# A change to a kernel

A Trainium2 kernel in raw Bass. Each change is traced through the code before it is run; then its result is given, and at the end why.

## The inputs

The reference program's inputs, by name, type and shape:

~~~text
x: float32 [3125, 256]
src: int32 [50000]
dst: int32 [50000]
edge_attr_128: float32 [50000, 128]
edge_weight: float32 [50000]
L0_gnn_W0: float32 [512, 406]
L0_gnn_b0: float32 [406]
L0_gnn_W1: float32 [406, 323]
L0_gnn_b1: float32 [323]
L0_gnn_W2: float32 [323, 256]
L0_gnn_b2: float32 [256]
L0_gnn_Wg: float32 [128, 256]
L1_gnn_W: float32 [4, 256, 64]
L1_gnn_a_src: float32 [4, 64, 1]
L1_gnn_a_dst: float32 [4, 64, 1]
~~~

## The kernel

This version passes the check below. Parts that the changes do not touch are left out, as marked.

~~~python
import numpy as np
import concourse.bass as bass
from concourse import mybir
from concourse.alu_op_type import AluOpType as ALU
from contextlib import ExitStack
P = 128
BLOCKS_PER_GROUP = 4
TABLES = 2
Y_RING = 16
SUM_LAG = 3
NEG_SLOPE = 0.2
LN_EPS = 1e-5
DENOM_EPS = 1e-10
LOWEST = -3.0e38
def build_program(nc, xT, x, src_cols, dst_cols, src_row, dst_row, eT, w_cols,
                  W0, b0, W1, b1, W2, b2, Wg, Wcat, WcatT, a_src, a_dst, out):
    f32, f32r, bf16, i32 = mybir.dt.float32, mybir.dt.float32r, mybir.dt.bfloat16, mybir.dt.int32
    ACT, AX = mybir.ActivationFunctionType, mybir.AxisListType
    D, N = xT.shape
    E = src_row.shape[0]
    H0, H1, OUT = W0.shape[1], W1.shape[1], W2.shape[1]
    HEADS, HD = a_src.shape[0], a_src.shape[1]
    DK = D // P
    NT = -(-N // P)
    NB = -(-E // P)
    NG = -(-NB // BLOCKS_PER_GROUP)
    GE = BLOCKS_PER_GROUP * P
    HE, HW = GE // 2, P // 2
# ... lines 29 to 34 stand in the diff
    KS = S1[2] + R1
    C1 = F1 + 1
    C2 = -(-H1 // P)
# ... lines 38 to 44 left out
    assert C2 == 3 and 0 < R2 and 2 * R2 <= Q and R2 + 2 <= Q
    AW = OUT + 2
    BW = OUT + HEADS
# ... lines 48 to 50 left out
    TQ = NT * HEADS
    ZERO_ROW = NG * P
    ACC0 = ZERO_ROW + P
    HROWS = ACC0 + TR
    assert D % P == 0 and N + P <= TR and TQ <= P and HEADS == 4
    assert 0 < R1 <= 32 and NG <= P and Y_RING % TABLES == 0
    def rows_of_tile(t):
        return min(P, N - t * P)
    def rows_of_block(b):
        return min(P, E - b * P)
    def blocks_of_group(g):
        return range(g * BLOCKS_PER_GROUP, min((g + 1) * BLOCKS_PER_GROUP, NB))
    def blocks_of_pair(q):
        return range(2 * q, min(2 * q + 2, NB))
    def pairs_of_group(g):
# ... lines 66 to 71 stand in the diff
        return P if c < F1 else R1
    def k2(m):
        return min(K2, H1 - m * K2)
    def same_rows(blocks):
        full = [b for b in blocks if rows_of_block(b) == P]
        return [r for r in (full, [b for b in blocks if rows_of_block(b) < P]) if r]
    ctx = ExitStack()
    with ctx:
        def sb(name, shape, dt=f32, scope=ctx):
            return scope.enter_context(nc.sbuf_tensor(name, shape, dt))
# ... lines 82 to 86 left out
        HT = nc.dram_tensor("HT", [N, BW], f32).ap()
        DT = nc.dram_tensor("DT", [N, HEADS], f32).ap()
        RD = nc.dram_tensor("RD", [1, E], bf16).ap()
        RL = nc.dram_tensor("RL", [1, E], bf16).ap()
        accA = [nc.dram_tensor(f"accA{k}", [TR, AW], f32).ap() for k in range(TABLES)]
        HB = nc.dram_tensor("HB", [HROWS, BW], f32).ap()
        ident = sb("ident", [P, P])
        ident_r = sb("ident_r", [P, P], f32r)
        lower = sb("lower", [P, P])
        ones = sb("ones", [P, P])
        iota_row = sb("iota_row", [P, P])
        p_i = sb("p_i", [P, 1], i32)
        p_f = sb("p_f", [P, 1])
# ... lines 100 to 102 left out
        dst_f = sb("dst_f", [P, NB])
# ... lines 104 to 185 left out
        sc, s1, s2 = ExitStack(), ExitStack(), ExitStack()
# ... lines 187 to 189 left out
        cden = sb("cden", [P, NT, HEADS], f32, sc)
        stats = sb("stats", [P, NT, 6], f32, sc)
        part_i = sb("part_i", [P, 2, NG], i32, sc)
        part_f = sb("part_f", [P, 2, NG], f32, sc)
        win_tile = sb("win_tile", [P, NG], f32, sc)
        keep = sb("keep", [P, NG], f32, sc)
        steps = sb("steps", [P, 2, NG], f32, sc)
        worst = sb("worst", [P, 3], f32, sc)
        outside = sb("outside", [1, 1], i32, sc)
        in_tile = sb("in_tile", [P, NG, NT], bf16, sc)
        reached = sb("reached", [P, NT, NG], bf16, sc)
        n_f = sb("n_f", [P, NT], f32, sc)
        base_f = sb("base_f", [P, 1], f32, sc)
        passed = sb("passed", [P, NT], f32, sc)
        there = sb("there", [P, NT], f32, sc)
        row_f = sb("row_f", [P, NT], f32, sc)
        row_i = sb("row_i", [P, NT], i32, sc)
        node = sb("node", [P, NT, HEADS], f32, sc)
        ADC = 14
        picked = sb("picked", [P, ADC, HEADS, NT], f32, sc)
        ad_w = sb("ad_w", [P, NG, HEADS], f32, sc)
# ... lines 211 to 220 stand in the diff
        scale = sb("scale", [P, NT], f32, sc)
        Wc = sb("Wc", [P, DK, OUT + 2 * HEADS], f32, sc)
        TSR = 2
# ... lines 224 to 226 left out
        WcT = sb("WcT", [P, DK, OUT], f32, s1)
        ablk = sb("ablk", [P, DK, 2 * HEADS], f32, s1)
        hst = sb("hst", [P, 4, BW], f32, s1)
# ... lines 230 to 245 stand in the diff
        top_all = sb("top_all", [P, 1], f32, s2)
        neg_top = sb("neg_top", [P, 1], f32, s2)
        ad_u = sb("ad_u", [P, HEADS], f32, s2)
        eq_lowb = sb("eq_lowb", [P, P], f32, s2)
        dup_u = sb("dup_u", [P, 1], f32, s2)
        dst_u = sb("dst_u", [P, P], i32, s2)
        trash_u = sb("trash_u", [P, 1], f32, s2)
        to_u = sb("to_u", [P, 1], i32, s2)
        s2.close()
# ... lines 255 to 276 left out
        x1T_u = sb("x1T_u", [P, DK, P], f32, su)
        hst_u = sb("hst_u", [P, BW], f32, su)
        su.close()
# ... lines 280 to 292 stand in the diff
        s_ldx = [sem(f"s_ldx{i}") for i in range(4)]
        s_ldi = sem("s_ldi")
        s_ldg = sem("s_ldg")
# ... lines 296 to 364 left out
        s_rem = [sem(f"s_rem{i}") for i in range(2)]
        s_adw = sem("s_adw")
        s_hot = sem("s_hot")
        s_ad = sem("s_ad")
        s_sc = sem("s_sc")
        s_topc = sem("s_topc")
        s_sp = sem("s_sp")
        s_mg = sem("s_mg")
        s_nm = sem("s_nm")
        s_drop = sem("s_drop")
        s_ex = sem("s_ex")
        s_hg = [sem(f"s_hg{i}") for i in range(HGR)]
        s_win = sem("s_win")
        s_xb = sem("s_xb")
        s_S = sem("s_S")
        s_dk = sem("s_dk")
        s_carry = sem("s_carry")
        s_hd = [sem(f"s_hd{i}") for i in range(HISTR)]
        s_st = sem("s_st")
        s_fin = [sem(f"s_fin{i}") for i in range(NC)]
        s_factor = sem("s_factor")
# ... lines 386 to 399 left out
        whole = E // GE
        GROUP_ROWS = [r for r in ((0, whole // 16 * 16, GE), (whole // 16 * 16, whole, GE), (whole, NG, E % GE))
                      if r[0] < r[1] and r[2]]
        RDS = 2 * len(GROUP_ROWS)
        PARTS = 4
        tiles_per_part = -(-NT // PARTS)
# ... lines 406 to 412 stand in the diff
            n = rows_of_tile(t)
            return [r for r in ((0, n // 16 * 16), (n // 16 * 16, n)) if r[0] < r[1]]
        def stores(ring, slot):
            return 16 * sum(len(pieces(t)) for t in range(slot, NT, ring))
        def group_arrivals(ring, g):
            return 16 * sum(len(blocks_of_group(i)) for i in range(g % ring, g + 1, ring))
# ... lines 419 to 441 left out
        def wait_windows_stored(eng):
            for k in range(HISTR):
                eng.wait_ge(s_hd[k], ring_total(HISTR, k, NG))
# ... lines 445 to 450 left out
        def _(dve):
# ... lines 452 to 522 left out
                const(dve.tensor_copy(rem_b[0:rows, a:e], rem_i[0:rows, a:e]), "rem")
# ... lines 524 to 551 left out
            def window_hot(g):
# ... lines 553 to 556 left out
                dve.tensor_scalar(hot1[:, g % TWR, 0:n], rel[:, g % RLR, 0:n], half_f[:, :], None,
                                  ALU.is_equal).then_inc(s_hot1, 1)
# ... lines 559 to 575 left out
            def multiply(q):
# ... lines 577 to 581 left out
                dve.tensor_tensor(mf[0:n, q % 2, 0:k, :].rearrange("p i d -> p (i d)"), P2[0:n, 0:k * OUT],
                                  gate[0:n, q % 2, 0:k, :].rearrange("p i d -> p (i d)"), ALU.mult).then_inc(s_mul, 1)
# ... lines 584 to 587 left out
            def equality(g, i):
                dve.wait_ge(s_bc[g % 2], 16 * (g // 2 + 1))
                for b in blocks_of_group(g)[2 * i:2 * i + 2]:
                    n, j = rows_of_block(b), b % BLOCKS_PER_GROUP
                    same = bcast_i[0:n, g % 2, j * P:j * P + n]
# ... lines 593 to 598 left out
                    dve.scalar_tensor_tensor(eq_low[0:n, b % 2, 0:n], same, src_f[0:n, b:b + 1], lower[0:n, 0:n],
                                             ALU.is_equal, ALU.mult, accum_out=dup[0:n, b:b + 1]).then_inc(s_dup, 1)
            def table_rows(g):
                dve.wait_ge(s_dup, blocks_of_group(g)[-1] + 1)
# ... lines 603 to 661 left out
            def mean_residual(c):
# ... lines 663 to 666 left out
                dve.tensor_tensor(rows[:, 0], rows[:, 0], rows[:, 1], ALU.add).then_inc(s_sum, 1)
# ... lines 668 to 673 left out
                for j, t in enumerate(tiles):
                    n = rows_of_tile(t)
                    dve.scalar_tensor_tensor(xn[0:n, t, :], rows[0:n, 0, j, 0:OUT], cinv[0:n, t, 0:1],
                                             xn[0:n, t, :], ALU.mult, ALU.add).then_inc(s_res, 1)
# ... lines 678 to 701 left out
            const(dve.tensor_tensor(keep[:, 1:NG], win_tile[:, 1:NG], win_tile[:, 0:NG - 1], ALU.is_equal), "keep")
            const(dve.tensor_tensor(in_tile[:, :, :], win_tile[:, :].unsqueeze(2).to_broadcast([P, NG, NT]),
                                    tile_row[:, :].unsqueeze(1).to_broadcast([P, NG, NT]), ALU.is_equal))
            const(dve.tensor_tensor(steps[:, 0, :], low_all[:, 1, :], low, ALU.subtract))
            const(dve.scalar_tensor_tensor(steps[:, 0, :], low_all[:, 4, :], float(P // HW), steps[:, 0, :], ALU.mult, ALU.max))
            const(dve.tensor_tensor(steps[:, 1, 1:NG], low[:, 0:NG - 1], low[:, 1:NG], ALU.subtract))
            const(dve.tensor_reduce(worst[:, 0:1], steps[:, 0, :], AX.X, ALU.max))
            const(dve.tensor_reduce(worst[:, 1:2], steps[:, 1, 1:NG], AX.X, ALU.max))
            const(dve.scalar_tensor_tensor(worst[:, 2:3], worst[:, 1:2], float(P), worst[:, 0:1], ALU.mult, ALU.max))
            const(dve.tensor_scalar(outside[:, :], worst[0:1, 2:3], float(P), None, ALU.is_ge), "outside")
            const(dve.memset(neg_m[:, 0:1], -LOWEST), "no maximum")
            if rows_of_block(NB - 1) < P:
                const(dve.memset(score[:, NB - 1, :], LOWEST))
            dve.wait_ge(s_hc, NT)
            const(dve.tensor_copy(iota_p, iota_row[:, :]))
            const(dve.tensor_copy(node_p, node[:, :, :]))
            def window_scores(k):
                v = slice(k * ADC, (k + 1) * ADC)
                const(dve.tensor_tensor(picked[:, :, :, :],
                                        node_p.rearrange("p t h -> p h t").unsqueeze(1).to_broadcast([P, ADC, HEADS, NT]),
                                        in_tile[:, v, :].unsqueeze(2).to_broadcast([P, ADC, HEADS, NT]), ALU.mult))
                const(dve.tensor_reduce(ad_w[:, v, :], picked[:, :, :, :], AX.X, ALU.add))
                const(dve.tensor_copy(ad_p[:, 0, v, :], ad_w[:, v, :]))
# ... lines 725 to 815 stand in the diff
                const(dve.tensor_tensor(reached[:, :, :], low.unsqueeze(1).to_broadcast([P, NT, NG]),
                                        n_f[:, :].unsqueeze(2).to_broadcast([P, NT, NG]), ALU.is_le))
                const(dve.tensor_reduce(passed[:, :], reached[:, :, :], AX.X, ALU.add))
                const(dve.tensor_scalar(there[:, 0:1], passed[:, 0:1], 0.0, None, ALU.is_gt))
                const(dve.tensor_tensor(there[:, 1:NT], passed[:, 1:NT], passed[:, 0:NT - 1], ALU.is_gt))
                const(dve.tensor_scalar(row_f[:, :], passed[:, :], float(P), base_f[:, :], ALU.mult, ALU.add))
                const(dve.tensor_tensor(row_f[:, :], row_f[:, :], there[:, :], ALU.mult))
                const(dve.tensor_scalar(row_i[:, :], row_f[:, :], float(ZERO_ROW), None, ALU.add), "rows")
# ... lines 824 to 844 stand in the diff
                                    ALU.mult))
            const(dve.tensor_reduce(scale[:, :], chosen[:, :, :], AX.X, ALU.add), "scale")
            b2 = [0]
            def step(ins, name=None):
                b2[0] += 1
                ins.then_inc(s_b2, 1)
                dve.wait_ge(s_b2, b2[0])
# ... lines 852 to 858 stand in the diff
                dve.wait_ge(s_ht[2], stores(4, 2))
                dve.wait_ge(s_ht[3], stores(4, 3))
                dve.wait_ge(s_st, 32)
                wait_windows_stored(dve)
                step(dve.tensor_copy(srcf_u[:, :], src_c[:, :]), "enter")
                step(dve.tensor_scalar(srct_u[:, :], srcf_u[:, :], trash[:, :], None, ALU.subtract))
                step(dve.memset(m_u[:, OUT:OUT + 1], 1.0))
                step(dve.memset(m_u[:, OUT + 1:AW], 0.0))
                step(dve.memset(h2_u[k2(C2 - 1) // 32 * 32:K2, C2 - 1, :], 1.0), "ones")
                for b in range(NB):
                    n = rows_of_block(b)
                    dve.wait_ge(s_vg, 32 * (b + 1))
                    step(dve.tensor_tensor(GA_u[0:n, :], GA_u[0:n, :], GB_u[0:n, 0:H0], ALU.add))
                    step(dve.tensor_tensor(GA_u[0:n, :], GA_u[0:n, :], GB_u[0:n, H0:2 * H0], ALU.add), ("rows", b))
                    dve.wait_ge(s_vl, 32 * (b + 1))
                    step(dve.tensor_scalar(eq_u[0:n, 0:n], src_u[0:n, 0:n], srcf_u[0:n, b:b + 1], None, ALU.is_equal))
                    step(dve.scalar_tensor_tensor(eql_u[0:n, 0:n], src_u[0:n, 0:n], srcf_u[0:n, b:b + 1], lower[0:n, 0:n],
                                                  ALU.is_equal, ALU.mult, accum_out=dupa_u[0:n, :]), ("equality", b))
                    step(dve.scalar_tensor_tensor(tof_u[0:n, :], dupa_u[0:n, :], 0.0, srct_u[0:n, b:b + 1],
                                                  ALU.is_equal, ALU.mult))
# ... lines 879 to 901 left out
                for b in range(NB):
                    n = rows_of_block(b)
                    dve.wait_ge(s_vg, 32 * (NB + b + 1))
                    step(dve.tensor_tensor(score[0:n, b, :], Hg[0:n, 0, OUT:BW], ad_u[0:n, :], ALU.add), ("score", b))
                runs = same_rows(range(NB))
                for run in runs:
                    n, b, k = rows_of_block(run[0]), run[0], len(run)
                    v = score[0:n, b:b + k, :]
                    step(dve.scalar_tensor_tensor(v, v, NEG_SLOPE, v, ALU.mult, ALU.max))
                for run in runs:
                    n, b, k = rows_of_block(run[0]), run[0], len(run)
                    v = score[0:n, b:b + k, :]
                    step(dve.tensor_tensor(v, v, w_c[0:n, b:b + k].unsqueeze(2).to_broadcast([n, k, HEADS]), ALU.mult))
                step(dve.tensor_reduce(top[:, :], score[:, :, :].rearrange("p b h -> p (b h)"), AX.X, ALU.max), "top")
                dve.wait_ge(s_top, 1)
                step(dve.tensor_scalar(neg_top[:, :], top_all[:, :], -1.0, None, ALU.mult), "neg")
                dve.wait_ge(s_vact, VACT1 + 1)
                for b in range(NB):
                    n = rows_of_block(b)
                    dve.wait_ge(s_vl, 32 * NB + 16 * NT + 16 * (b + 1))
                    if b >= 1:
# ... lines 923 to 929 stand in the diff
                    step(dve.scalar_tensor_tensor(to_f[0:n, 1:2], dup_u[0:n, :], 0.0, to_f[0:n, 0:1],
# ... lines 931 to 938 stand in the diff
                v = slice(t0, t0 + k)
                dve.wait_ge(s_fin[c], 16 * k)
                wide = scale[:, v].unsqueeze(2).to_broadcast([P, k, HEADS])
                dve.tensor_tensor(cden[:, v, :], fin[:, v, OUT:BW], wide, ALU.mult).then_inc(s_den, 1)
                dve.wait_ge(s_den, 3 * c + 1)
                dve.tensor_scalar(cden[:, v, :], cden[:, v, :], DENOM_EPS, None, ALU.add).then_inc(s_den, 1)
# ... lines 945 to 947 left out
                factors = bank[6 + c % 2][:, 0:k * HEADS].rearrange("p (t h) -> p t h", h=HEADS)
                dve.tensor_tensor(factors, cinv[:, v, :], wide, ALU.mult).then_inc(s_den, 1)
                dve.wait_ge(s_den, 3 * c + 3)
                def attended(j):
                    return bank[3 * (c % 2) + j // 2][:, j % 2 * OUT:(j % 2 + 1) * OUT]
                for j in range(0, k, 2):
                    m = min(2, k - j)
                    last = weigh(bank[3 * (c % 2) + j // 2][:, 0:m * OUT].rearrange("p (t d) -> p t d", d=OUT),
# ... lines 956 to 958 left out
                for j, t in enumerate(tiles):
                    n = rows_of_tile(t)
                    dve.tensor_tensor(xn[0:n, t, :], xn[0:n, t, :], attended(j)[0:n], ALU.add).then_inc(s_res, 1)
# ... lines 962 to 968 left out
        def _(sp):
            sp.dma_start(W0f[:, :, :], W0.rearrange("(k p) n -> p k n", p=P)).then_inc(s_w0, 16)
            for i in range(PARTS):
                sp.dma_start(xTf[:, :, part_cols(i)],
                             xT[:, part_cols(i)].rearrange("(k p) n -> p k n", p=P)).then_inc(s_ldx[i], 16)
                if i == 0:
                    sp.dma_start(b0b[:, :], b0.partition_broadcast(P)).then_inc(s_b0, 16)
# ... lines 976 to 997 left out
            sp.wait_ge(s_dc, DC["rem"])
# ... lines 999 to 1031 left out
            for g in range(NG):
# ... lines 1033 to 1038 left out
                sp.dma_start(ef[:, g % 2, 0:n], eT[:, g * GE:g * GE + n]).then_inc(s_e[g % 2], 16)
                if g >= 2:
                    sp.wait_ge(s_dup, g * BLOCKS_PER_GROUP - BLOCKS_PER_GROUP)
                sp.dma_start(bcast_i[:, g % 2, 0:n],
                             src_row[g * GE:g * GE + n].partition_broadcast(P)).then_inc(s_bc[g % 2], 16)
# ... lines 1044 to 1059 left out
            for h in range(HEADS):
                k, r = divmod(h * HD, P)
                sp.dma_start(ablk[r:r + HD, k, h:h + 1], a_src[h, :, :]).then_inc(s_ldc, 16)
                sp.dma_start(ablk[r:r + HD, k, HEADS + h:HEADS + h + 1], a_dst[h, :, :]).then_inc(s_ldc, 16)
# ... lines 1064 to 1067 left out
                for r, e in pieces(t):
                    sp.dma_start(HT[t * P + r:t * P + e, :], hst[r:e, t % 4, :]).then_inc(s_ht[t % 4], 16)
            sp.wait_ge(s_hc, NT)
# ... lines 1071 to 1089 stand in the diff
                    sp.dma_start(W1u[0:k1(c), c, :], W1[c * P:c * P + k1(c), :]).then_inc(s_vw, 16)
                for m in range(C2):
                    sp.dma_start(W2u[0:k2(m), m, :], W2[m * K2:m * K2 + k2(m), :]).then_inc(s_vw, 16)
# ... lines 1093 to 1102 left out
                for b in range(NB):
# ... lines 1104 to 1108 left out
                    sp.dma_start(src_u[:, 0:n], src_row[b * P:b * P + n].partition_broadcast(P)).then_inc(s_vl, 16)
# ... lines 1110 to 1121 left out
                for b in range(NB):
# ... lines 1123 to 1125 left out
                    sp.dma_start(dst_u[:, 0:n], dst_row[b * P:b * P + n].partition_broadcast(P)).then_inc(s_vl, 16)
# ... lines 1127 to 1135 left out
        def _(pool):
# ... lines 1137 to 1177 left out
            for g in range(NG):
                if g >= HGR:
                    pool.wait_ge(s_xb, g - HGR + 1)
# ... lines 1181 to 1185 left out
            with if_outside(pool):
# ... lines 1187 to 1207 left out
                for b in range(NB):
                    n = rows_of_block(b)
                    if b >= 1:
                        pool.wait_ge(s_b2, B2[("score", b - 1)])
# ... lines 1212 to 1217 left out
                for b in range(NB):
                    n = rows_of_block(b)
                    if b >= 1:
                        pool.wait_ge(s_b2, B2[("weighed", b - 1)])
# ... lines 1222 to 1226 left out
                    add_to_table(HB, to_u[0:n, :], hist[0:n, 0, :]).then_inc(s_vs, 16)
# ... lines 1228 to 1233 left out
        def _(pe):
# ... lines 1235 to 1263 left out
            def first_hidden(g, c):
                u, e = C1 * g + c, edges_of_group(g)
                if c == 0:
                    pe.wait_ge(s_ga[g % GAR], group_arrivals(GAR, g))
# ... lines 1268 to 1337 left out
            for s in range(-1, NG + 2):
                if s == 0:
                    pe.wait_ge(s_n0l, NT)
                    pe.wait_ge(s_dc, DC["ones"])
# ... lines 1342 to 1362 left out
            pe.wait_ge(s_ldc, 16 * (2 + 2 * HEADS))
# ... lines 1364 to 1369 left out
            def x1_transposes(t):
# ... lines 1371 to 1374 left out
                for k in range(DK):
                    last = pe.transpose(bank[4 + t % 4][:, k * P:k * P + n], xn[0:n, t, k * P:(k + 1) * P],
                                        ident[0:n, 0:n])
                last.then_inc(s_x1t, 1)
            def node_products(t):
# ... lines 1380 to 1383 left out
                for k in range(DK):
                    last = pe.matmul(bank[t % 4][0:n, 0:OUT + 2 * HEADS], x1T[:, t % XTR, k, 0:n], Wc[:, k, :],
                                     start=k == 0, stop=k == DK - 1)
                last.then_inc(s_H, 1)
            for t in range(NT + 2):
                if t < NT:
# ... lines 1390 to 1430 stand in the diff
                for b in range(NB):
                    n = rows_of_block(b)
                    pe.wait_ge(s_b2, B2[("rows", b)])
                    for c in range(C1):
                        last = pe.transpose(bank[0][0:k1(c), c * P:c * P + n], GA_u[0:n, c * P:c * P + k1(c)], ident[0:n, 0:n])
                    last.then_inc(s_vpe, 1)
                    pe.wait_ge(s_vact, VACT * b + 1)
                    for m in range(C2):
                        for c in range(C1):
                            last = pe.matmul(bank[1 + m][0:k2(m), 0:n], W1u[0:k1(c), c, m * K2:m * K2 + k2(m)],
# ... lines 1441 to 1444 left out
                    for m in range(C2):
                        k = k2(m) + (m == C2 - 1)
                        pe.matmul(bank[4][0:n, 0:OUT], h2_u[0:k, m, 0:n], W2u[0:k, m, :], start=m == 0, stop=m == C2 - 1)
                    pe.matmul(bank[5][0:n, 0:OUT], e_u[:, 0:n], Wgu[:, :], start=True, stop=True).then_inc(s_vpe, 1)
                    pe.wait_ge(s_b2, B2[("gated", b)])
                    pe.matmul(bank[6][0:n, 0:AW], eq_u[0:n, 0:n], m_u[0:n, :], start=True, stop=True).then_inc(s_vpe, 1)
                for t in range(NT):
                    n = rows_of_tile(t)
                    pe.wait_ge(s_vact, VACT * NB + 4 * t + 2)
                    for k in range(DK):
                        last = pe.transpose(bank[0][:, k * P:k * P + n], xn[0:n, t, k * P:(k + 1) * P], ident[0:n, 0:n])
                    last.then_inc(s_vpe, 1)
                    pe.wait_ge(s_vact, VACT * NB + 4 * t + 3)
                    for k in range(DK):
                        last = pe.matmul(bank[1][0:n, 0:OUT + 2 * HEADS], x1T_u[:, k, 0:n], Wc[:, k, :],
                                         start=k == 0, stop=k == DK - 1)
                    last.then_inc(s_vpe, 1)
                for b in range(NB):
                    n = rows_of_block(b)
# ... lines 1464 to 1470 stand in the diff
            act.wait_ge(s_H, t + 1)
            if t >= 4:
                act.wait_ge(s_ht[t % 4], 16 * (t // 4))
            copy(node[0:n, t, :], bank[t % 4][0:n, BW:BW + HEADS])
            copy(hst[0:n, t % 4, :], bank[t % 4][0:n, 0:BW]).then_inc(s_hc, 1)
        @block.scalar
        def _(act):
# ... lines 1478 to 1524 left out
            def tanh2(g, m):
# ... lines 1526 to 1529 left out
                act.activation(h2f[:, m, 0:n], PL1[u % 2][:, 0:n], ACT.Tanh, bias=b1c[:, m:m + 1]).then_inc(s_tanh2, 1)
# ... lines 1531 to 1562 left out
            act.wait_ge(s_dc, DC["ones"])
# ... lines 1564 to 1589 left out
            copy(Wc[:, :, OUT:OUT + 2 * HEADS],
                 bank[0][:, 0:DK * 8].rearrange("p (i c) -> p i c", c=8)).then_inc(s_wac, 1)
            act.wait_ge(s_dc, DC["node clear"])
            def deviations(c, u):
# ... lines 1594 to 1596 left out
                act.activation(std[:, v], mv[:, v, 1], ACT.Sqrt, bias=eps[:, :]).then_inc(s_std, 1)
            def normalise(c, u):
                act.wait_ge(s_shift, u + 1)
                for t in tiles_of_chunk(c):
                    n = rows_of_tile(t)
                    act.activation(xn[0:n, t, :], xn[0:n, t, :], ACT.Identity, bias=shift[0:n, t:t + 1],
                                   scale=rstd[0:n, t:t + 1]).then_inc(s_x1, 1)
            deviations(0, 0)
            for t in range(NT):
# ... lines 1606 to 1613 left out
                copy(x1T[:, t % XTR, :, 0:n],
                     bank[4 + t % 4][:, 0:DK * P].rearrange("p (k r) -> p k r", r=P)[:, :, 0:n]).then_inc(s_x1c, 1)
                if t >= 2:
                    rows_copy(act, copy, t - 2)
# ... lines 1618 to 1639 stand in the diff
                for b in range(NB):
                    n = rows_of_block(b)
                    act.wait_ge(s_vpe, VPE * b + 1)
                    act.activation(h1_u[:, 0:F1, 0:n], bank[0][:, 0:F1 * P].rearrange("p (c e) -> p c e", e=P)[:, :, 0:n],
                                   ACT.Tanh)
                    act.activation(h1_u[0:R1, F1, 0:n], bank[0][0:R1, F1 * P:F1 * P + n], ACT.Tanh).then_inc(s_vact, 1)
                    act.wait_ge(s_vpe, VPE * b + 2)
                    for m in range(C2):
                        last = act.activation(h2_u[0:k2(m), m, 0:n], bank[1 + m][0:k2(m), 0:n], ACT.Tanh,
                                              bias=b1u[0:k2(m), m:m + 1])
# ... lines 1650 to 1653 left out
                    copy(gate_u[0:n, :], bank[5][0:n, 0:OUT]).then_inc(s_vact, 1)
# ... lines 1655 to 1657 left out
                    copy(sum_u[0:n, :], bank[6][0:n, 0:AW]).then_inc(s_vact, 1)
                for t in range(NT):
                    n = rows_of_tile(t)
                    act.wait_ge(s_b2, B2[("moments", t)])
                    act.activation(std[:, t:t + 1], mv[:, t:t + 1, 1], ACT.Sqrt, bias=eps[:, :]).then_inc(s_vact, 1)
                    act.wait_ge(s_b2, B2[("shift", t)])
                    act.activation(xn[0:n, t, :], xn[0:n, t, :], ACT.Identity, bias=shift[0:n, t:t + 1],
                                   scale=rstd[0:n, t:t + 1]).then_inc(s_vact, 1)
                    act.wait_ge(s_vpe, VPE * NB + 2 * t + 1)
                    copy(x1T_u[:, :, 0:n], bank[0][:, 0:DK * P].rearrange("p (k r) -> p k r", r=P)[:, :, 0:n]).then_inc(s_vact, 1)
# ... lines 1668 to 1671 left out
                    copy(hst_u[0:n, :], bank[1][0:n, 0:BW]).then_inc(s_vact, 1)
                act.wait_ge(s_b2, B2["neg"])
                act.activation(score[:, :, :], score[:, :, :], ACT.Exp, bias=neg_top[:, :]).then_inc(s_vact, 1)
                for b in range(NB):
# ... lines 1676 to 1679 left out
                    copy(hist[0:n, 0, 0:BW], bank[0][0:n, 0:BW]).then_inc(s_vact, 1)
# ... lines 1681 to 1713 left out
~~~

## The check

Each version is built for the chip and then run in the instruction-level simulator with its race detector on. The run must end, and the outputs must be finite and agree with the reference within bounds. A version can fail by a data race, a semaphore race, a deadlock, NaN or inf, wrong values, a read of memory that it has not written, or a refusal by the build. The simulator fills memory that was never written with NaN and refuses most reads of bytes that still belong to an earlier tile. The race detector takes semaphore waits and drains, with what follows from them, as order. Queue order serves between TensorE's matmuls and transposes, except in the row-tile case below; on another engine it does not order a compute instruction's write after an earlier compute instruction's read, whatever the distance. It also counts as data races, when nothing orders them, two engines on one PSUM bank and 32-partition quadrant, reads included; two matmuls from different row tiles of one tiling mode into one bank and quadrant; and two Pool instructions in which different Q7 cores both read or both write the same 16 partitions, the cores being counted from each operand's start partition. A wait on an engine's compute instruction covers its earlier compute instructions. Most reads of SBUF or PSUM bytes last written under another tensor's name are refused, padding included.

## Change 1, to the kernel above

~~~diff
--- before.py
+++ after.py
@@ -29,6 +29,7 @@
     rest = E % GE
     assert rest == 0 or rest > HE
     NPAIR = -(-NB // 2)
+    NQ = NG // 2
     F1 = H0 // P
     R1 = H0 - F1 * P
     S1 = (0, 32, 64)
@@ -66,6 +67,8 @@
         return range(2 * g, min(2 * g + 2, NPAIR))
     def pairs(g):
         return list(pairs_of_group(g)) if 0 <= g < NG else []
+    def blocks_of_window_pair(q):
+        return [b for g in (2 * q, 2 * q + 1) for b in blocks_of_group(g)]
     def edges_of_group(g):
         return min(GE, E - g * GE)
     def k1(c):
@@ -211,10 +214,10 @@
         ad_rest = sb("ad_rest", [P, ADC, HEADS], f32, sc)
         ad_p = sb("ad_p", [P, 3, NG, HEADS], bf16, sc)
         score = sb("score", [P, NB, HEADS], f32, sc)
-        top_c = sb("top_c", [P, NG], f32, sc)
-        neg_m = sb("neg_m", [P, NG + 1], f32, sc)
-        drop = sb("drop", [P, NG], f32, sc)
-        drop_k = sb("drop_k", [P, NG], f32, sc)
+        top_c = sb("top_c", [P, NQ], f32, sc)
+        neg_m = sb("neg_m", [P, NQ + 1], f32, sc)
+        drop = sb("drop", [P, NQ], f32, sc)
+        drop_k = sb("drop_k", [P, NQ], f32, sc)
         last_g = sb("last_g", [P, NT, NG], bf16, sc)
         factor = sb("factor", [P, NG], f32, sc)
         chosen = sb("chosen", [P, NT, NG], f32, sc)
@@ -230,16 +233,14 @@
         s1.close()
         HGR = 12
         Hg = sb("Hg", [P, HGR * BLOCKS_PER_GROUP, BW], f32, sc)
-        REMG = 2
-        rem = sb("rem", [P, 2, REMG * GE], bf16, s2)
-        HOTR = 4
-        hot = sb("hot", [P, HOTR, GE], bf16, s2)
-        XBR = 3
-        xb = sb("xb", [P, XBR, BLOCKS_PER_GROUP, BW], f32, s2)
-        in_window = sb("in_window", [P, XBR, BLOCKS_PER_GROUP, P], f32, s2)
+        rem = sb("rem", [P, 2, 2 * GE], bf16, s2)
+        hot = sb("hot", [P, 2, 2 * GE], bf16, s2)
+        XBR = 4
+        xb = sb("xb", [P, XBR * BLOCKS_PER_GROUP, BW], f32, s2)
+        in_window = sb("in_window", [P, XBR * BLOCKS_PER_GROUP, P], f32, s2)
         diag = sb("diag", [P, 2, P], f32, s2)
         top_g = sb("top_g", [P, 2], f32, s2)
-        HISTR = 8
+        HISTR = 6
         hist = sb("hist", [P, HISTR, BW], f32, s2)
         fin = sb("fin", [P, NT, BW], f32, s2)
         top = sb("top", [P, 1], f32, s2)
@@ -280,13 +281,13 @@
         sc.close()
         bank = [ctx.enter_context(nc.psum_tensor(f"bank{i}", [P, 512], f32)) for i in range(8)]
         PT, PL1, PG, P2, PY = bank[0:2], bank[2:4], bank[4], bank[5], bank[6:8]
-        PAD, PTOP, PS = bank[0:2], bank[2:4], bank[4:8]
+        PAD, PTOP, PS = bank[0], bank[1], bank[5:8]
         def bank_n0(u):
             return bank[(u + 6) % 8]
-        iota_p, node_p = bank[2][:, P:2 * P], bank[3][:, P:P + NT * HEADS].rearrange("p (t h) -> p t h", h=HEADS)
-        GH = BLOCKS_PER_GROUP * HEADS
-        def weight_p(g):
-            return bank[2][:, 2 * P + g % XBR * GH:2 * P + (g % XBR + 1) * GH].rearrange("p (k h) -> p k h", h=HEADS)
+        iota_p, node_p = bank[2][:, 0:P], bank[2][:, P:P + NT * HEADS].rearrange("p (t h) -> p t h", h=HEADS)
+        QH = 2 * BLOCKS_PER_GROUP * HEADS
+        def weight_p(q):
+            return bank[3 + q % 2][:, 0:QH].rearrange("p (k h) -> p k h", h=HEADS)
         s_const = sem("s_const")
         s_dc = sem("s_dc")
         s_ldw = sem("s_ldw")
@@ -406,7 +407,7 @@
         part_of_tile = [t // tiles_per_part for t in range(NT)]
         def part_cols(i):
             return slice(i * tiles_per_part * P, min((i + 1) * tiles_per_part * P, N))
-        assert NG % REMG == 0 and NG % ADC == 0 and HGR > 3
+        assert NG % 2 == 0 and NG % ADC == 0 and ADC % 2 == 0 and HGR > 6 and HGR % 2 == 0
         def ring_total(ring, slot, n):
             return 16 * len([i for i in range(n) if i % ring == slot])
         def pieces(t):
@@ -725,91 +726,94 @@
                 const(dve.tensor_tensor(ad_rest[:, :, :], ad_w[:, v, :], ad_p[:, 0, v, :], ALU.subtract))
                 const(dve.tensor_copy(ad_p[:, 1, v, :], ad_rest[:, :, :]))
                 dve.tensor_tensor(ad_p[:, 2, v, :], ad_rest[:, :, :], ad_p[:, 1, v, :], ALU.subtract).then_inc(s_adw, 1)
-            def one_hot(g):
-                n, load = edges_of_group(g), g // REMG
-                if g % REMG == 0:
-                    dve.wait_ge(s_rem[load % 2], 16 * (load // 2 + 1))
-                if g >= HOTR:
-                    dve.wait_ge(s_ad, g - HOTR + 1)
-                a = (g % REMG) * GE
-                dve.tensor_scalar(hot[:, g % HOTR, 0:n], rem[:, load % 2, a:a + n], p_f[:, :], None,
-                                  ALU.is_equal).then_inc(s_hot, 1)
-            def window_rows(g):
-                if g >= XBR:
-                    dve.wait_ge(s_S, g - XBR + 1)
-                for run in same_rows(blocks_of_group(g)):
+            def one_hot(q):
+                n = edges_of_group(2 * q) + edges_of_group(2 * q + 1)
+                dve.wait_ge(s_rem[q % 2], 16 * (q // 2 + 1))
+                if q >= 2:
+                    dve.wait_ge(s_ad, q - 1)
+                dve.tensor_scalar(hot[:, q % 2, 0:n], rem[:, q % 2, 0:n], p_f[:, :], None, ALU.is_equal).then_inc(s_hot, 1)
+            def window_rows(q):
+                if q >= 2:
+                    dve.wait_ge(s_S, 2 * (q - 1))
+                for run in same_rows(blocks_of_window_pair(q)):
                     n, b, k = rows_of_block(run[0]), run[0], len(run)
-                    j = b % BLOCKS_PER_GROUP
-                    last = dve.tensor_tensor(in_window[0:n, g % XBR, j:j + k, :],
+                    j = b % (XBR * BLOCKS_PER_GROUP)
+                    last = dve.tensor_tensor(in_window[0:n, j:j + k, :],
                                              iota_p[0:n].unsqueeze(1).to_broadcast([n, k, P]),
                                              rem_c[0:n, b:b + k].unsqueeze(2).to_broadcast([n, k, P]), ALU.is_equal)
                 last.then_inc(s_win, 1)
-            def edge_scores(g):
-                blocks = blocks_of_group(g)
+            def edge_scores(q):
+                blocks = blocks_of_window_pair(q)
                 runs = same_rows(blocks)
-                dve.wait_ge(s_hg[g % HGR], group_arrivals(HGR, g))
-                dve.wait_ge(s_ad, g + 1)
+                dve.wait_ge(s_hg[2 * q % HGR], group_arrivals(HGR, 2 * q))
+                dve.wait_ge(s_hg[(2 * q + 1) % HGR], group_arrivals(HGR, 2 * q + 1))
+                dve.wait_ge(s_ad, q + 1)
                 for run in runs:
                     n, b, k = rows_of_block(run[0]), run[0], len(run)
-                    j, r = b % BLOCKS_PER_GROUP, b % (HGR * BLOCKS_PER_GROUP)
+                    j, r = b - blocks[0], b % (HGR * BLOCKS_PER_GROUP)
                     last = dve.tensor_tensor(
                         score[0:n, b:b + k, :], Hg[0:n, r:r + k, OUT:BW],
-                        PAD[g % 2][0:n, j * HEADS:(j + k) * HEADS].rearrange("p (k h) -> p k h", h=HEADS), ALU.add)
+                        PAD[0:n, j * HEADS:(j + k) * HEADS].rearrange("p (k h) -> p k h", h=HEADS), ALU.add)
                 last.then_inc(s_sc, 1)
-                dve.wait_ge(s_sc, 3 * g + 1)
+                dve.wait_ge(s_sc, 3 * q + 1)
                 for run in runs:
                     n, b, k = rows_of_block(run[0]), run[0], len(run)
                     v = score[0:n, b:b + k, :]
                     last = dve.scalar_tensor_tensor(v, v, NEG_SLOPE, v, ALU.mult, ALU.max)
                 last.then_inc(s_sc, 1)
-                dve.wait_ge(s_sc, 3 * g + 2)
+                dve.wait_ge(s_sc, 3 * q + 2)
                 for run in runs:
                     n, b, k = rows_of_block(run[0]), run[0], len(run)
                     v = score[0:n, b:b + k, :]
                     last = dve.tensor_tensor(v, v, w_c[0:n, b:b + k].unsqueeze(2).to_broadcast([n, k, HEADS]), ALU.mult)
                 last.then_inc(s_sc, 1)
-                dve.wait_ge(s_sc, 3 * g + 3)
-                dve.tensor_reduce(top_c[:, g:g + 1], score[:, blocks[0]:blocks[-1] + 1, :].rearrange("p b h -> p (b h)"),
+                dve.wait_ge(s_sc, 3 * q + 3)
+                dve.tensor_reduce(top_c[:, q:q + 1], score[:, blocks[0]:blocks[-1] + 1, :].rearrange("p b h -> p (b h)"),
                                   AX.X, ALU.max).then_inc(s_topc, 1)
-                dve.wait_ge(s_topc, 2 * g + 1)
-                if g >= 2:
-                    dve.wait_ge(s_sp, g - 1)
-                dve.tensor_scalar(diag[:, g % 2, :], ident[:, :], top_c[:, g:g + 1], None, ALU.mult).then_inc(s_topc, 1)
-            def running_maximum(g):
-                dve.wait_ge(s_sp, g + 1)
-                if g >= 2:
-                    dve.wait_ge(s_nm, g - 1)
-                dve.tensor_reduce(top_g[:, g % 2:g % 2 + 1], PTOP[g % 2][:, 0:P], AX.X, ALU.max).then_inc(s_mg, 1)
-                dve.wait_ge(s_mg, g + 1)
-                if g >= 1:
-                    dve.wait_ge(s_nm, g)
-                dve.scalar_tensor_tensor(neg_m[:, g + 1:g + 2], top_g[:, g % 2:g % 2 + 1], -1.0, neg_m[:, g:g + 1],
+                dve.wait_ge(s_topc, 2 * q + 1)
+                if q >= 2:
+                    dve.wait_ge(s_sp, q - 1)
+                dve.tensor_scalar(diag[:, q % 2, :], ident[:, :], top_c[:, q:q + 1], None, ALU.mult).then_inc(s_topc, 1)
+            def running_maximum(q):
+                dve.wait_ge(s_sp, q + 1)
+                if q >= 2:
+                    dve.wait_ge(s_nm, q - 1)
+                dve.tensor_reduce(top_g[:, q % 2:q % 2 + 1], PTOP[:, 0:P], AX.X, ALU.max).then_inc(s_mg, 1)
+                dve.wait_ge(s_mg, q + 1)
+                if q >= 1:
+                    dve.wait_ge(s_nm, q)
+                dve.scalar_tensor_tensor(neg_m[:, q + 1:q + 2], top_g[:, q % 2:q % 2 + 1], -1.0, neg_m[:, q:q + 1],
                                          ALU.mult, ALU.min).then_inc(s_nm, 1)
             def weigh(o, rows, weights, n, k):
                 return dve.tensor_tensor(o.rearrange("p k (h d) -> p k h d", d=HD),
                                          rows.rearrange("p k (h d) -> p k h d", d=HD),
                                          weights.unsqueeze(3).to_broadcast([n, k, HEADS, HD]), ALU.mult)
             def weighted_rows(g):
-                dve.wait_ge(s_ex, g + 1)
+                dve.wait_ge(s_ex, g // 2 + 1)
                 for run in same_rows(blocks_of_group(g)):
                     n, b, k = rows_of_block(run[0]), run[0], len(run)
-                    j, r = b % BLOCKS_PER_GROUP, b % (HGR * BLOCKS_PER_GROUP)
-                    last = weigh(xb[0:n, g % XBR, j:j + k, 0:OUT], Hg[0:n, r:r + k, 0:OUT],
-                                 weight_p(g)[0:n, j:j + k], n, k)
+                    j, i = b % (XBR * BLOCKS_PER_GROUP), b % (2 * BLOCKS_PER_GROUP)
+                    r = b % (HGR * BLOCKS_PER_GROUP)
+                    last = weigh(xb[0:n, j:j + k, 0:OUT], Hg[0:n, r:r + k, 0:OUT], weight_p(g // 2)[0:n, i:i + k], n, k)
                 last.then_inc(s_xb, 1)
             def carry_window(g):
-                dve.wait_ge(s_drop, g + 1)
-                dve.tensor_tensor(drop_k[:, g:g + 1], drop[:, g:g + 1], keep[:, g:g + 1], ALU.mult).then_inc(s_dk, 1)
+                q = g // 2
+                if g % 2 == 0:
+                    dve.wait_ge(s_drop, q + 1)
+                    dve.tensor_tensor(drop_k[:, q:q + 1], drop[:, q:q + 1], keep[:, g:g + 1], ALU.mult).then_inc(s_dk, 1)
                 dve.wait_ge(s_S, g + 1)
                 if g >= HISTR:
                     dve.wait_ge(s_hd[g % HISTR], 16 * (g // HISTR))
                 if g == 0:
                     dve.tensor_copy(hist[:, 0, 0:BW], PS[0][:, 0:BW]).then_inc(s_carry, 1)
                     return
-                dve.wait_ge(s_dk, g + 1)
+                carried = keep[:, g:g + 1]
+                if g % 2 == 0:
+                    dve.wait_ge(s_dk, q + 1)
+                    carried = drop_k[:, q:q + 1]
                 dve.wait_ge(s_carry, g)
-                dve.scalar_tensor_tensor(hist[:, g % HISTR, 0:BW], hist[:, (g - 1) % HISTR, 0:BW], drop_k[:, g:g + 1],
-                                         PS[g % 4][:, 0:BW], ALU.mult, ALU.add).then_inc(s_carry, 1)
+                dve.scalar_tensor_tensor(hist[:, g % HISTR, 0:BW], hist[:, (g - 1) % HISTR, 0:BW], carried,
+                                         PS[g % 3][:, 0:BW], ALU.mult, ALU.add).then_inc(s_carry, 1)
             def last_rows():
                 const(dve.tensor_scalar(n_f[:, :], tile_row[:, :], float(P), p_f[:, :], ALU.mult, ALU.add))
                 const(dve.tensor_scalar(base_f[:, :], p_f[:, :], float(-P - ZERO_ROW), None, ALU.add))
@@ -824,21 +828,26 @@
                 const(dve.tensor_tensor(last_g[:, :, 0:NG - 1], reached[:, :, 0:NG - 1], reached[:, :, 1:NG], ALU.subtract))
                 const(dve.tensor_copy(last_g[:, :, NG - 1:NG], reached[:, :, NG - 1:NG]), "last")
             window_scores(0)
-            for i in range(-3, NG + 1):
-                if 0 <= i < NG:
-                    weighted_rows(i)
-                if 0 <= i + 1 < NG:
-                    window_rows(i + 1)
-                    edge_scores(i + 1)
-                if i + 3 < NG:
-                    one_hot(i + 3)
-                if 0 <= i - 1 < NG:
-                    carry_window(i - 1)
-                if 0 <= i + 1 < NG:
-                    running_maximum(i + 1)
-                if i >= 0 and i % ADC == 2 and i // ADC + 1 < NG // ADC:
-                    window_scores(i // ADC + 1)
-                if i == ADC // 2:
+            for q in range(-3, NQ + 1):
+                if 0 <= q < NQ:
+                    weighted_rows(2 * q)
+                if 0 <= q - 1:
+                    carry_window(2 * q - 2)
+                if 0 <= q + 1 < NQ:
+                    running_maximum(q + 1)
+                if 0 <= q < NQ:
+                    weighted_rows(2 * q + 1)
+                if 0 <= q - 1:
+                    carry_window(2 * q - 1)
+                if 0 <= q + 2 < NQ:
+                    edge_scores(q + 2)
+                if 0 <= q + 1 < NQ:
+                    window_rows(q + 1)
+                if q + 3 < NQ:
+                    one_hot(q + 3)
+                if q >= 0 and 2 * q % ADC == 2 and 2 * q // ADC + 1 < NG // ADC:
+                    window_scores(2 * q // ADC + 1)
+                if q == ADC // 4:
                     last_rows()
             dve.wait_ge(s_factor, 1)
             const(dve.tensor_tensor(chosen[:, :, :], last_g[:, :, :], factor[:, :].unsqueeze(1).to_broadcast([P, NT, NG]),
@@ -852,7 +861,7 @@
                 B2[name] = b2[0]
             with if_outside(dve):
                 dve.wait_ge(s_S, NG)
-                dve.wait_ge(s_ad, NG)
+                dve.wait_ge(s_ad, NQ)
                 dve.wait_ge(s_carry, NG)
                 dve.wait_ge(s_ht[0], stores(4, 0))
                 dve.wait_ge(s_ht[1], stores(4, 1))
@@ -923,7 +932,7 @@
                         dve.wait_ge(s_vpe, VPE1 + b)
                         dve.wait_ge(s_vs, 16 * (NB + b))
                     same = dst_u[0:n, 0:n]
-                    step(dve.tensor_scalar(in_window[0:n, 0, 0, 0:n], same, dst_f[0:n, b:b + 1], None, ALU.is_equal))
+                    step(dve.tensor_scalar(in_window[0:n, 0, 0:n], same, dst_f[0:n, b:b + 1], None, ALU.is_equal))
                     step(dve.scalar_tensor_tensor(eq_lowb[0:n, 0:n], same, dst_f[0:n, b:b + 1], lower[0:n, 0:n],
                                                   ALU.is_equal, ALU.mult, accum_out=dup_u[0:n, :]), ("duplicates", b))
                     step(dve.tensor_scalar(to_f[0:n, 0:1], dst_f[0:n, b:b + 1], trash[0:n, :], None, ALU.subtract))
@@ -931,8 +940,8 @@
                                                   ALU.is_equal, ALU.mult))
                     step(dve.tensor_scalar(to_u[0:n, :], to_f[0:n, 1:2], trash_u[0:n, :], None, ALU.add), ("row", b))
                     dve.wait_ge(s_vg, 64 * NB + 16 * (b + 1))
-                    step(dve.tensor_copy(xb[0:n, 0, 0, OUT:BW], score[0:n, b, :]))
-                    step(weigh(xb[0:n, 0, 0:1, 0:OUT], Hg[0:n, 0:1, 0:OUT], score[0:n, b:b + 1, :], n, 1), ("weighed", b))
+                    step(dve.tensor_copy(xb[0:n, 0, OUT:BW], score[0:n, b, :]))
+                    step(weigh(xb[0:n, 0:1, 0:OUT], Hg[0:n, 0:1, 0:OUT], score[0:n, b:b + 1, :], n, 1), ("weighed", b))
             def attention_residual(c):
                 tiles = tiles_of_chunk(c)
                 k, t0 = len(tiles), tiles[0]
@@ -1071,19 +1080,18 @@
             full = N // P
             sp.dma_start(DT[0:full * P, :].rearrange("(t p) h -> p t h", p=P), node[:, 0:full, :]).then_inc(s_st, 16)
             sp.dma_start(DT[full * P:N, :], node[0:N - full * P, full, :]).then_inc(s_st, 16)
-            def load_remainders(i):
-                a, n = i * REMG * GE, min(REMG * GE, E - i * REMG * GE)
-                if i >= 2:
-                    sp.wait_ge(s_hot, (i - 1) * REMG)
-                sp.dma_start(rem[:, i % 2, 0:n], RD[0, a:a + n].partition_broadcast(P)).then_inc(s_rem[i % 2], 16)
-            load_remainders(0)
-            load_remainders(1)
-            for g in range(-3, NG):
-                if g >= 0:
-                    sp.wait_ge(s_carry, g + 1)
-                    sp.dma_start(HB[g * P:(g + 1) * P, :], hist[:, g % HISTR, :]).then_inc(s_hd[g % HISTR], 16)
-                if g % 2 == 1 and (g + 7) // 2 < NG // REMG:
-                    load_remainders((g + 7) // 2)
+            def load_remainders(q):
+                a, n = 2 * q * GE, min(2 * GE, E - 2 * q * GE)
+                if q >= 2:
+                    sp.wait_ge(s_hot, q - 1)
+                sp.dma_start(rem[:, q % 2, 0:n], RD[0, a:a + n].partition_broadcast(P)).then_inc(s_rem[q % 2], 16)
+            for q in range(-5, NQ):
+                if q + 5 < NQ:
+                    load_remainders(q + 5)
+                if q >= 0:
+                    for g in (2 * q, 2 * q + 1):
+                        sp.wait_ge(s_carry, g + 1)
+                        sp.dma_start(HB[g * P:(g + 1) * P, :], hist[:, g % HISTR, :]).then_inc(s_hd[g % HISTR], 16)
             with if_outside(sp):
                 sp.wait_ge(s_b2, B2["enter"])
                 for c in range(C1):
@@ -1390,41 +1398,43 @@
                     x1_transposes(t)
                 if t >= 2:
                     node_products(t - 2)
-            def destination_scores(g):
-                pe.wait_ge(s_hot, g + 1)
-                pe.wait_ge(s_adw, g // ADC + 1)
-                if g >= 2:
-                    pe.wait_ge(s_sc, 3 * (g - 2) + 1)
-                for j, b in enumerate(blocks_of_group(g)):
+            def destination_scores(q):
+                pe.wait_ge(s_hot, q + 1)
+                pe.wait_ge(s_adw, 2 * q // ADC + 1)
+                if q >= 1:
+                    pe.wait_ge(s_sc, 3 * (q - 1) + 1)
+                for j, b in enumerate(blocks_of_window_pair(q)):
                     n = rows_of_block(b)
                     for part in range(3):
-                        last = pe.matmul(PAD[g % 2][0:n, j * HEADS:(j + 1) * HEADS], hot[:, g % HOTR, j * P:j * P + n],
-                                         ad_p[:, part, g, :], start=part == 0, stop=part == 2)
+                        last = pe.matmul(PAD[0:n, j * HEADS:(j + 1) * HEADS], hot[:, q % 2, j * P:j * P + n],
+                                         ad_p[:, part, b // BLOCKS_PER_GROUP, :], start=part == 0, stop=part == 2)
                 last.then_inc(s_ad, 1)
-            def spread_maxima(g):
-                pe.wait_ge(s_topc, 2 * g + 2)
-                if g >= 2:
-                    pe.wait_ge(s_mg, g - 1)
-                pe.matmul(PTOP[g % 2][:, 0:P], ones[:, :], diag[:, g % 2, :], start=True, stop=True).then_inc(s_sp, 1)
+            def spread_maxima(q):
+                pe.wait_ge(s_topc, 2 * q + 2)
+                if q >= 1:
+                    pe.wait_ge(s_mg, q)
+                pe.matmul(PTOP[:, 0:P], ones[:, :], diag[:, q % 2, :], start=True, stop=True).then_inc(s_sp, 1)
             def window_sums(g):
-                pe.wait_ge(s_win, g + 1)
+                pe.wait_ge(s_win, g // 2 + 1)
                 pe.wait_ge(s_xb, g + 1)
-                if g >= 4:
-                    pe.wait_ge(s_carry, g - 3)
-                for j, b in enumerate(blocks_of_group(g)):
-                    n = rows_of_block(b)
-                    last = pe.matmul(PS[g % 4][:, 0:BW], in_window[0:n, g % XBR, j, :], xb[0:n, g % XBR, j, :],
-                                     start=j == 0, stop=b == blocks_of_group(g)[-1])
+                if g >= 3:
+                    pe.wait_ge(s_carry, g - 2)
+                blocks = blocks_of_group(g)
+                for b in blocks:
+                    n, j = rows_of_block(b), b % (XBR * BLOCKS_PER_GROUP)
+                    last = pe.matmul(PS[g % 3][:, 0:BW], in_window[0:n, j, :], xb[0:n, j, :],
+                                     start=b == blocks[0], stop=b == blocks[-1])
                 last.then_inc(s_S, 1)
             pe.wait_ge(s_hc, NT)
             pe.wait_ge(s_x1c, NT)
-            for i in range(-2, NG):
-                if i + 2 < NG:
-                    destination_scores(i + 2)
-                if 0 <= i + 1 < NG:
-                    spread_maxima(i + 1)
-                if i >= 0:
-                    window_sums(i)
+            for q in range(-3, NQ):
+                if q >= 0:
+                    window_sums(2 * q)
+                    window_sums(2 * q + 1)
+                if 0 <= q + 2 < NQ:
+                    spread_maxima(q + 2)
+                if q + 3 < NQ:
+                    destination_scores(q + 3)
             with if_outside(pe):
                 pe.wait_ge(s_b2, B2["ones"])
                 pe.wait_ge(s_vw, 16 * VW)
@@ -1464,7 +1474,7 @@
                     pe.wait_ge(s_b2, B2[("weighed", b)])
                     if b >= 1:
                         pe.wait_ge(s_vact, VACT1 + 1 + b)
-                    pe.matmul(bank[0][0:n, 0:BW], in_window[0:n, 0, 0, 0:n], xb[0:n, 0, 0, :],
+                    pe.matmul(bank[0][0:n, 0:BW], in_window[0:n, 0, 0:n], xb[0:n, 0, :],
                               start=True, stop=True).then_inc(s_vpe, 1)
         def rows_copy(act, copy, t):
             n = rows_of_tile(t)
@@ -1618,22 +1628,24 @@
             rows_copy(act, copy, NT - 2)
             rows_copy(act, copy, NT - 1)
             act.wait_ge(s_dc, DC["no maximum"])
-            for g in range(NG):
-                act.wait_ge(s_nm, g + 1)
-                act.activation(drop[:, g:g + 1], neg_m[:, g:g + 1], ACT.Exp, bias=neg_m[:, g + 1:g + 2], scale=-1.0)\
+            for q in range(NQ):
+                act.wait_ge(s_nm, q + 1)
+                act.activation(drop[:, q:q + 1], neg_m[:, q:q + 1], ACT.Exp, bias=neg_m[:, q + 1:q + 2], scale=-1.0)\
                     .then_inc(s_drop, 1)
-                if g >= XBR:
-                    act.wait_ge(s_S, g - XBR + 1)
-                for run in same_rows(blocks_of_group(g)):
+                if q >= 2:
+                    act.wait_ge(s_S, 2 * (q - 1))
+                for run in same_rows(blocks_of_window_pair(q)):
                     n, b, k = rows_of_block(run[0]), run[0], len(run)
-                    j = b % BLOCKS_PER_GROUP
-                    act.activation(weight_p(g)[0:n, j:j + k], score[0:n, b:b + k, :], ACT.Exp,
-                                   bias=neg_m[0:n, g + 1:g + 2])
-                    last = act.activation(xb[0:n, g % XBR, j:j + k, OUT:BW], score[0:n, b:b + k, :], ACT.Exp,
-                                          bias=neg_m[0:n, g + 1:g + 2])
+                    j, i = b % (XBR * BLOCKS_PER_GROUP), b % (2 * BLOCKS_PER_GROUP)
+                    act.activation(weight_p(q)[0:n, i:i + k], score[0:n, b:b + k, :], ACT.Exp,
+                                   bias=neg_m[0:n, q + 1:q + 2])
+                    last = act.activation(xb[0:n, j:j + k, OUT:BW], score[0:n, b:b + k, :], ACT.Exp,
+                                          bias=neg_m[0:n, q + 1:q + 2])
                 last.then_inc(s_ex, 1)
-            act.activation(factor[:, :], neg_m[:, 1:NG + 1], ACT.Exp, bias=neg_m[:, NG:NG + 1], scale=-1.0)\
-                .then_inc(s_factor, 1)
+            for i in range(2):
+                last = act.activation(factor[:, :].rearrange("p (q i) -> p q i", i=2)[:, :, i], neg_m[:, 1:NQ + 1], ACT.Exp,
+                                      bias=neg_m[:, NQ:NQ + 1], scale=-1.0)
+            last.then_inc(s_factor, 1)
             with if_outside(act):
                 act.wait_ge(s_b2, B2["ones"])
                 act.wait_ge(s_vw, 16 * VW)
~~~

### Trace

1. Hunks in order.
- `NQ = NG // 2` and `blocks_of_window_pair` are added.
- `top_c`, `drop`, `drop_k` get NQ columns and `neg_m` gets NQ+1.
- `rem` and `hot` keep their bytes but hold two pair slots. `xb` and `in_window` become 16 block slots (XBR 4), and `hist` gets 6.
- PSUM: PAD is bank 0, PTOP bank 1, `iota_p`/`node_p` bank 2, `weight_p` banks 3/4, PS banks 5 to 7.
- DVE helpers go to pair indices, except `weighted_rows` and `carry_window`. The DVE loop is reordered.
- The fallback waits for `s_ad` NQ and uses the flatter shapes.
- SP loads remainders per pair. The PE loop and the ACT loop run per pair, and `factor` is written by two strided activations.

2. Space. Two blocks of OUT in `P2[0:n, 0:k * OUT]` and the 512-column bank bound OUT by 256, so BW is at most 260. `xb` gains 4160 B, `in_window` 2048 B, and `hist` loses 2080 B; the small arrays lose some more. Net growth is under 4.2 KB. The total cannot be formed, since many allocations are left out.

3. Startup order. DVE trip -3 does `one_hot(0)` (`s_hot` 1). PE trip -3 does `destination_scores(0)` (`s_ad` 1). DVE -2 does `edge_scores(0)` (`s_topc` 2), then `one_hot(1)`. PE -2 does `spread_maxima(0)`, then scores(1) with `s_sc` >= 1. DVE -1 does `running_maximum(0)`, `edge_scores(1)`, `window_rows(0)`, and `one_hot(2)` with `s_ad` >= 1. DVE 0 does `weighted_rows(0)` on `s_ex` 1, which ACT gives after `s_nm` 1. `running_maximum(1)` needs `s_sp` 2 from PE -1, which needs `s_topc` 4 and `s_mg` 1, both from DVE -1. No cycle appears here.

4. Middle trip q on DVE. `carry_window(2q-2)` needs `s_S` 2q-1. PE trip q-1 gives it once `s_xb` is 2q-1, `s_win` is q and `s_carry` is 2q-4, all from DVE trips up to q-1. `window_sums(2q-1)` needs `s_carry` 2q-3, given by `carry_window(2q-4)` in DVE trip q-1. `running_maximum(q+1)` needs `s_sp` q+2, issued by PE trip q-1 after those sums; its `s_topc` 2q+4 comes from `edge_scores(q+1)` in DVE q-1. `edge_scores(q+2)` needs `s_ad` q+3, whose `s_hot` q+3 came from DVE q-1. ACT pair q needs `s_S` 2q-2, from PE trip q-2. Everything points backwards in time.

5. Last trips. At DVE q = NQ only `carry_window(NG-2)` and `(NG-1)` run. They need `s_drop` NQ and `s_S` NG, which PE trip NQ-1 gives. `weighted_rows(NG-1)` ran in DVE trip NQ-1, so `s_xb` reaches NG.

6. Can SP block? `load_remainders(q+5)` in SP trip q waits for `s_hot` q+4, that is `one_hot(q+3)` in DVE trip q. That operation's data came from the load in SP trip q-2. The stores follow and wait for carries of DVE trip q+1. A `hist` reuse by `carry_window(6)` in DVE trip 4 needs store 0, from SP trip 0. It drains.

7. Is the single PAD bank shared by two engines at once? `pe.wait_ge(s_sc, 3 * (q - 1) + 1)` is met by the PAD-reading add of pair q-1, and DVE reads only after `s_ad` q+1. The eight blocks use 32 disjoint columns, and each start/stop chain closes before the next `start`. That suits the Trainium skill's page on PSUM: clearing the bits does not clear data. PTOP is closed likewise by `s_mg` q and `s_sp` q+1.

8. Banks 3 and 4: ACT writes `weight_p(q)` after `act.wait_ge(s_S, 2 * (q - 1))`. Sums up to 2q-3 imply `s_xb` 2q-2, so both reads of `weight_p(q-2)` are over. While DVE reads pair q, ACT writes the other bank for q+1. Bank 2 is touched only by DVE in this phase, after `s_hc` NT. PE waits for `s_hc` and `s_x1c` before taking its banks.

9. PS with three banks: `if g >= 3: pe.wait_ge(s_carry, g - 2)` means `carry_window(g-3)` has finished, the last reader of bank 5 + g%3.

10. `xb` and `in_window`: pair q covers slots 8(q%2) to 8(q%2)+7, with no wrap. Writers wait for `s_S` 2(q-1), which includes sums of pair q-2; `weighted_rows` inherits this through `s_ex`. PE sees ACT's columns OUT:BW through `s_ex`, then `s_xb`. Across the `Hg` ring, 48 is a multiple of 8, and edge reads precede `weighted_rows`, whose `s_xb` gates the next gather. The gather for group 2q+5 needs `s_xb` 2q-6, long since met.

11. `hot`: pair q waits for `s_ad` q-1, hence pair q-2 is read. `rem`: a load waits for `s_hot` q-1. `diag` is closed by `s_sp` q-1 and `top_g` by `s_nm` q-1. `hist[g % 6]`: `s_hd` at 16*(g//6) covers the store, and the wait for `s_carry` g covers the DVE reader of that slot.

12. Does an odd group lose a rescale? Both groups of a pair use `neg_m[:, q+1]`, so the odd carry needs only `keep`; the even one uses `drop[:, q]` times `keep`. `drop[:, 0]` is exp(-3e38 + ...) = 0, finite. `keep[:, 0:1]` is read at g = 0; its writer is not in the printed lines, and the read existed before the change. `factor[2q+i]` uses `neg_m[:, q+1]`, which matches.

13. `window_scores(1)` runs at q = 1 (2 % 14 == 2) and `(2)` at q = 8. They are needed by scores(7) in PE trip 4 and scores(14) in trip 11. ADC is even, so a pair never spans two chunks. `ad_rest` is rewritten only after several `const` operations of the next call; the helper's body is left out.

14. Partial last block: `same_rows` splits it, slices stay contiguous, and `score[:, NB - 1, :]` is preset to LOWEST, so the full-partition maximum reads written data. `edges_of_group(2q) + edges_of_group(2q+1)` is contiguous in `rem`.

15. Operands: DVE instructions take at most one tensor from PSUM, and all PSUM writes are fp32. The `weigh` patterns keep k <= 4. Fallback shapes `in_window[0:n, 0, 0:n]` and `xb[0:n, 0:1, 0:OUT]` match their matmul and `weigh`. `s_ad` NQ and `s_S` NG are the reached totals.

16. Weighing: no fault is found. The riskiest new access is ACT's write of `weight_p(q)` into a bank that DVE reads; `act.wait_ge(s_S, 2 * (q - 1))` closes it. Remaining doubt is the SBUF total and unseen lines. The forecast is a pass.

Verdict before the run: it passes the check (chance of passing: 84 in 100).

### Result

The version passed the check. It also gave the right result on a Trainium2 chip.

## Why change 1 passed

A near version failed with a data race:

~~~text
PsumBankConflict: PSUM bank conflict (core 0): DVE READ(bank2) and the earlier Activation WRITE(bank2) both use PSUM bank 2, partitions 0-31, and nothing orders them: the earlier instruction is Activation instruction #2597 and engine DVE is only synchronized with Activation instructions through #2595.
Prior Instruction I-81997 : ACT Activation out=[dt.float32@bank2_set+256:[[512, 128], [1, 32]]] in=[dt.float32@score_set:[[1564, 128], [1, 32]], dt.float32@neg_m_set+1:[[50, 128], [1, 1]], 1, 0] func=ActivationFunctionType.Exp 
[cut]
~~~

From that version to this one (the hunks that bear on the fault; 5 others are left out):

~~~diff
--- before.py
+++ after.py
@@ -282,11 +282,11 @@
         bank = [ctx.enter_context(nc.psum_tensor(f"bank{i}", [P, 512], f32)) for i in range(8)]
         PT, PL1, PG, P2, PY = bank[0:2], bank[2:4], bank[4], bank[5], bank[6:8]
-        PAD, PTOP, PS = bank[0:2], bank[2:4], bank[4:8]
+        PAD, PTOP, PS = bank[0], bank[1], bank[5:8]
         def bank_n0(u):
             return bank[(u + 6) % 8]
-        iota_p, node_p = bank[2][:, P:2 * P], bank[3][:, P:P + NT * HEADS].rearrange("p (t h) -> p t h", h=HEADS)
+        iota_p, node_p = bank[2][:, 0:P], bank[2][:, P:P + NT * HEADS].rearrange("p (t h) -> p t h", h=HEADS)
         QH = 2 * BLOCKS_PER_GROUP * HEADS
         def weight_p(q):
-            return bank[2][:, 2 * P + q % 2 * QH:2 * P + (q % 2 + 1) * QH].rearrange("p (k h) -> p k h", h=HEADS)
+            return bank[3 + q % 2][:, 0:QH].rearrange("p (k h) -> p k h", h=HEADS)
         s_const = sem("s_const")
         s_dc = sem("s_dc")
@@ -1401,26 +1402,26 @@
                 pe.wait_ge(s_hot, q + 1)
                 pe.wait_ge(s_adw, 2 * q // ADC + 1)
-                if q >= 2:
-                    pe.wait_ge(s_sc, 3 * (q - 2) + 1)
+                if q >= 1:
+                    pe.wait_ge(s_sc, 3 * (q - 1) + 1)
                 for j, b in enumerate(blocks_of_window_pair(q)):
                     n = rows_of_block(b)
                     for part in range(3):
-                        last = pe.matmul(PAD[q % 2][0:n, j * HEADS:(j + 1) * HEADS], hot[:, q % 2, j * P:j * P + n],
+                        last = pe.matmul(PAD[0:n, j * HEADS:(j + 1) * HEADS], hot[:, q % 2, j * P:j * P + n],
                                          ad_p[:, part, b // BLOCKS_PER_GROUP, :], start=part == 0, stop=part == 2)
                 last.then_inc(s_ad, 1)
             def spread_maxima(q):
                 pe.wait_ge(s_topc, 2 * q + 2)
-                if q >= 2:
-                    pe.wait_ge(s_mg, q - 1)
-                pe.matmul(PTOP[q % 2][:, 0:P], ones[:, :], diag[:, q % 2, :], start=True, stop=True).then_inc(s_sp, 1)
+                if q >= 1:
+                    pe.wait_ge(s_mg, q)
+                pe.matmul(PTOP[:, 0:P], ones[:, :], diag[:, q % 2, :], start=True, stop=True).then_inc(s_sp, 1)
             def window_sums(g):
                 pe.wait_ge(s_win, g // 2 + 1)
                 pe.wait_ge(s_xb, g + 1)
-                if g >= 4:
-                    pe.wait_ge(s_carry, g - 3)
+                if g >= 3:
+                    pe.wait_ge(s_carry, g - 2)
                 blocks = blocks_of_group(g)
                 for b in blocks:
                     n, j = rows_of_block(b), b % (XBR * BLOCKS_PER_GROUP)
-                    last = pe.matmul(PS[g % 4][:, 0:BW], in_window[0:n, j, :], xb[0:n, j, :],
+                    last = pe.matmul(PS[g % 3][:, 0:BW], in_window[0:n, j, :], xb[0:n, j, :],
                                      start=b == blocks[0], stop=b == blocks[-1])
                 last.then_inc(s_S, 1)
~~~

In this version DVE runs `window_rows(q+1)`, which reads `iota_p`, after `running_maximum(q+1)`. That call raises `s_nm` and so lets ACT write `weight_p(q+1)`. No semaphore orders the two. What keeps them apart is placement: `iota_p` stays in `bank[2]`, while weights go to `bank[3 + q % 2][:, 0:QH]`. Reads of the weights themselves wait on `s_ex`, and reuse of their bank is closed by `act.wait_ge(s_S, 2 * (q - 1))`.

The near version kept the weights at `bank[2][:, 2 * P + q % 2 * QH:...]`. The message's ACT write at `bank2_set+256` with 32 columns and bias `neg_m_set+1` is `weight_p(0)`. The DVE read is not named; it is likely `iota_p` in `window_rows(0)`, which follows `running_maximum(0)` in trip -1 of the loop printed for this version; the near version's loop is not among the printed hunks.

The deciding rule is the check's, as the message applies it: two engines on one bank and 32-partition quadrant need an order, whatever the columns. The Trainium skill's PSUM page reports the same collision on trn2.

The kernel before the change also shared bank 2. There `window_rows(i + 1)` ran before `running_maximum(i + 1)`, and `weighted_rows` waited on `s_ex` before the next window.

Freeing banks left one PAD, one PTOP and three PS. `3 * (q - 1) + 1`, `s_mg` q and `s_carry` g - 2 guard their reuse.

The trace in hindsight. The forecast was right. Step 8 decided it: "Bank 2 is touched only by DVE in this phase", with weights in banks 3 and 4. It did not spell out that `window_rows(q+1)` now follows `running_maximum(q+1)`; step 16 names the reuse wait, which guards weight reads rather than `iota_p` reads.



The result settles step 2's open SBUF total (the net growth recounts to 4160 + 2048 - 2080 = 4128 bytes before the small arrays shrink) and the unseen writer of `keep[:, 0:1]` in step 12. Step 13's `ad_rest` order rested on the left-out body of `const`.

To carry over. When a pipeline is reordered, list for each PSUM bank every engine that touches any column of it, and check that a constant kept there is not read after the step that releases another engine's write to the same bank, unless the reader has first waited for that write.
